# A change to a kernel

A Trainium2 kernel in Tile. Each change is traced through the code before it is run; then its result is given, and at the end why.

## The inputs

From the reference program:

~~~python
kernel_name = 'mk_gnn_ffn_d4_gnn_r16_cf23c2'
~~~

The reference program's inputs, by name, type and shape:

~~~text
x: float32 [625, 512]
src: int32 [10000]
dst: int32 [10000]
edge_weight: float32 [10000]
L0_gnn_W: float32 [512, 512]
L0_gnn_b: float32 [512]
L0_ffn_ln1_g: float32 [512]
L0_ffn_ln1_b: float32 [512]
L0_ffn_Wq: float32 [512, 512]
L0_ffn_bq: float32 [512]
L0_ffn_Wk: float32 [512, 512]
L0_ffn_bk: float32 [512]
L0_ffn_Wv: float32 [512, 512]
L0_ffn_bv: float32 [512]
L0_ffn_Wo: float32 [512, 512]
L0_ffn_bo: float32 [512]
L0_ffn_gate_W: float32 [512, 8]
L0_ffn_gate_b: float32 [8]
L0_ffn_W1: float32 [8, 512, 2048]
L0_ffn_b1: float32 [8, 2048]
L0_ffn_W2: float32 [8, 2048, 512]
L0_ffn_b2: float32 [8, 512]
L1_gnn_W: float32 [512, 512]
L1_gnn_b: float32 [512]
L1_ffn_ln_g: float32 [512]
L1_ffn_ln_b: float32 [512]
L1_ffn_wg_group: float32 [512, 4]
L1_ffn_wg_inner: float32 [4, 512, 8]
L1_ffn_W1: float32 [4, 8, 512, 128]
L1_ffn_b1: float32 [4, 8, 128]
L1_ffn_W2: float32 [4, 8, 128, 512]
L1_ffn_b2: float32 [4, 8, 512]
L1_ffn_gln_g: float32 [4, 512]
L1_ffn_gln_b: float32 [4, 512]
L2_gnn_gate_W: float32 [512, 4]
L2_gnn_gate_b: float32 [4]
L2_gnn_Wl: float32 [4, 2, 512, 512]
L2_gnn_bl: float32 [4, 2, 512]
L2_gnn_Wr: float32 [4, 2, 512, 512]
L2_ffn_W_ih: float32 [4, 2048, 512]
L2_ffn_W_hh: float32 [4, 2048, 512]
L2_ffn_b_ih: float32 [4, 2048]
L2_ffn_b_hh: float32 [4, 2048]
L2_ffn_W_sel: float32 [4, 1536]
L2_ffn_b_sel: float32 [4]
L3_gnn_W1: float32 [512, 1024]
L3_gnn_b1: float32 [1024]
L3_gnn_W2: float32 [1024, 512]
L3_gnn_b2: float32 [512]
L3_ffn_pos_w: float32 [512, 1, 3]
L3_ffn_pos_b: float32 [512]
L3_ffn_qkv_w: float32 [1536, 512]
L3_ffn_qkv_b: float32 [1536]
L3_ffn_wo_w: float32 [512, 512]
L3_ffn_wo_b: float32 [512]
~~~

## The kernel

This version passes the check below. Parts that the changes do not touch are left out, as marked.

~~~python
from contextlib import ExitStack
import concourse.bass as bass
import concourse.tile as tile
from concourse import mybir
from concourse.bass import ds
from concourse._compat import with_exitstack
F32 = mybir.dt.float32
F16 = mybir.dt.float16
BF16 = mybir.dt.bfloat16
I32 = mybir.dt.int32
U32 = mybir.dt.uint32
U16 = mybir.dt.uint16
AF = mybir.ActivationFunctionType
ALU = mybir.AluOpType
AX = mybir.AxisListType
ET = mybir.EngineType
PSUM = bass.MemoryType.PSUM
DRAM = bass.MemoryType.DRAM
N, D, P, NT = 625, 512, 125, 5
KC = D // 128
HALVES = ((0, 313), (313, 312))
EDGES = 10000
EC = EDGES // P
CAP = 32
EPS = 1e-5
NEG = -3.0e38
FAR = -1.0e30
HEADS = 8
STEPS = 25
BLOCKS = N // STEPS
# ... lines 31 to 37 stand in the diff
        nc = tc.nc
        pool = lambda name, bufs, **k: stack.enter_context(tc.tile_pool(name=name, bufs=bufs, **k))
        self.keep = pool("keep", 1)
        self.dram = pool("scratch", 1, space=DRAM)
        self.stack = stack
        self.open_mid("right")
        part = self.keep.tile([128, 1], F32, name="part")
        nc.gpsimd.iota(part, pattern=[[0, 1]], base=0, channel_multiplier=1,
                       allow_small_or_imprecise_dtypes=True)
        self.ident = self.keep.tile([128, 128], F32, name="ident")
        nc.vector.tensor_scalar(self.ident, self.iota[:, :128], part, None, op0=ALU.is_equal)
        self.ones = self.keep.tile([128, 128], F32, name="ones")
        nc.vector.memset(self.ones, 1.0)
        nc.sync.dma_start(self.x, ins["x"].rearrange("(t p) d -> p t d", p=P))
        self.graph = {
            k: self.dram.tile([P, NT, N], F32, name=f"graph_{k}") for k in ("weighted", "mean", "sym")
        }
    def open_mid(self, side):
        self.outer, self.inner = (self.stack.enter_context(ExitStack()) for _ in range(2))
        pool = lambda of, name, bufs: of.enter_context(self.tc.tile_pool(name=name + side, bufs=bufs, side=side))
        self.weights = pool(self.outer, "weights", 3)
        self.small = pool(self.outer, "small", 2)
        mid = pool(self.inner, "mid", 1)
        self.iota = mid.tile([128, N], F32, name="iota")
# ... lines 62 to 64 left out
    def weight(self, src, a, behind=None):
# ... lines 66 to 69 left out
        self.nc.sync.dma_start(v, src)
        return v
    def row_bcast(self, pool, src, n, name, bufs=None):
        t = pool.tile([128, n], F32, name=name, **({"bufs": bufs} if bufs else {}))
        self.nc.scalar.dma_start(t, bass.AP(tensor=src.tensor, offset=src.offset, ap=[[0, 128], [1, n]]))
        return t
    def columns(self, pool, ps, src, n, name):
        rows = self.small.tile([128, 128], F32, name="rows")
        self.nc.scalar.dma_start(rows[:n], src)
        return self.flip(pool, ps, rows, n, name)
    def flip(self, pool, ps, rows, n, name):
        pt = ps.tile([128, 512], F32, name="pt")
        self.nc.tensor.transpose(pt[:, :n], rows[:n], self.ident[:n, :n])
        t = pool.tile([128, n], F32, name=name)
        self.nc.vector.tensor_copy(t, pt[:, :n])
        return t
    def rsqrt(self, out, v, shape):
# ... lines 87 to 92 left out
        nc.vector.tensor_scalar(s, s, -0.5, 1.5, op0=ALU.mult, op1=ALU.add)
        nc.vector.tensor_mul(out, out, s)
    def layernorm(self, dst, src, g=None, b=None, st=None):
        nc = self.nc
        mv = self.small.tile([P, NT, 2], F32, name="ln_mv")
        if st is None:
            st = self.small.tile([P, NT, 6], F32, name="ln_st")
            for t in range(NT):
                nc.vector.bn_stats(st[:, t], src[:, t])
# ... lines 102 to 107 left out
        for t in range(NT):
            if g is None:
                nc.vector.tensor_scalar(dst[:, t], src[:, t], mv[:, t, 0:1], r[:, t:t + 1],
                                        op0=ALU.subtract, op1=ALU.mult)
            else:
                nc.vector.scalar_tensor_tensor(dst[:, t], src[:, t], mv[:, t, 0:1], g[:P], op0=ALU.subtract, op1=ALU.mult)
                nc.vector.scalar_tensor_tensor(dst[:, t], dst[:, t], r[:, t:t + 1], b[:P], op0=ALU.mult, op1=ALU.add)
    def feature_major(self, ps, dst, src):
        nc = self.nc
        for t in range(NT):
            pt = ps.tile([128, 512], F32, name="pt")
            for k in range(KC):
                nc.tensor.transpose(pt[:, k * P:(k + 1) * P], src[:, t, k * 128:(k + 1) * 128],
                                    self.ident[:P, :P])
            self.copy(t, dst[:, :, t * P:(t + 1) * P], pt[:, :KC * P].rearrange("p (k n) -> p k n", k=KC))
    def copy(self, turn, dst, src):
        if turn % 2:
            self.nc.scalar.copy(dst, src)
        else:
            self.nc.vector.tensor_copy(dst, src)
    def top8(self, values, n, pool):
        nc = self.nc
        mx = pool.tile([P, n, 8], F32, name="top_v")
        at = pool.tile([P, n, 8], U32, name="top_i")
        for i in range(n):
            nc.vector.max(mx[:, i], values[:, i])
            nc.vector.max_index(at[:, i], mx[:, i], values[:, i])
        atf = pool.tile([P, n, 8], F32, name="top_f")
        nc.vector.tensor_copy(atf, at)
        return mx, atf
    def one_hot(self, out, atf, i, weight, n):
# ... lines 139 to 141 left out
        nc.vector.tensor_tensor(out, out, weight.to_broadcast([P, n, 8]), ALU.mult)
# ... lines 143 to 150 left out
    def aggregate_T(self, ps, dst, m, h):
        for f in range(KC):
            for i, (n0, w) in enumerate(HALVES):
# ... lines 154 to 157 left out
                self.copy(i, dst[:, f, n0:n0 + w], pa[:, :w])
    def linear(self, out, xT, t, w, start=True, stop=True):
        k_n = w.shape[1]
        for k in range(k_n):
            self.nc.tensor.matmul(out, xT[:, k, t * P:(t + 1) * P], w[:, k, :],
                                  start=start and k == 0, stop=stop and k == k_n - 1)
    def linear_T(self, out, xT, n0, w, wt, c, start=True, stop=True):
        k_n = wt.shape[1]
        for k in range(k_n):
            self.nc.tensor.matmul(out, wt[:, k, c * 128:(c + 1) * 128], xT[:, k, n0:n0 + w],
                                  start=start and k == 0, stop=stop and k == k_n - 1)
    def attention(self, qT, kT, v, wo, scale, topk, finish):
# ... lines 170 to 172 left out
        with ExitStack() as st:
            E = st.enter_context
            work = E(tc.tile_pool(name="att", bufs=2))
# ... lines 176 to 187 left out
            def softmax(i):
# ... lines 189 to 205 left out
                if topk:
# ... lines 207 to 211 left out
                    for x in range(2):
                        nc.vector.scalar_tensor_tensor(p[:, x], rest[:, x], NEG, p[:, x], op0=ALU.is_equal,
                                                       op1=ALU.mult, accum_out=tot[:, x:x + 1])
                nc.vector.reciprocal(rt, tot)
                for x in range(2):
                    if topk or x:
                        nc.scalar.activation(p[:, x], p[:, x], AF.Copy, scale=rt[:, x:x + 1])
                    else:
                        nc.vector.tensor_scalar(p[:, x], p[:, x], rt[:, x:x + 1], None, op0=ALU.mult)
                state[i] = p
                yield
            def transposes(i, x):
# ... lines 224 to 226 left out
                pt = ps.tile([P, 512], F32, name="ptr")
                for k in range(NT):
                    nc.tensor.transpose(pt[:, k * P:(k + 1) * P] if k < 4 else rest_o[:P, x * 128:x * 128 + P],
                                        p[:, x, k * P:(k + 1) * P], self.ident[:P, :P])
                nc.scalar.copy(pT[:, x, :4], pt[:, :4 * P].rearrange("p (k n) -> p k n", k=4))
                if x:
                    dst, src = pT[:, :, 4], rest_o[:P, :256].rearrange("p (x n) -> p x n", x=2)[:, :, :P]
                    if topk:
                        nc.scalar.copy(dst, src)
                    else:
                        nc.vector.tensor_copy(dst, src)
            def pv(i):
                t, c = turns[i]
                _, pT = state.pop(i)
# ... lines 241 to 248 left out
                if topk:
                    nc.scalar.copy(oT[:, c], o)
# ... lines 251 to 281 left out
def graph_and_L0_gnn(C):
    nc, tc, I = C.nc, C.tc, C.ins
    W0, W1 = 512, N - 512
    with ExitStack() as st:
        E = st.enter_context
        pool = E(tc.tile_pool(name="g", bufs=1))
        T = lambda shape, name, dtype=F32: pool.tile(shape, dtype, name=name)
        ints = T([P, 2, EC], "edge_i", I32)
        nc.sync.dma_start(ints[:, 0], I["src"].rearrange("(p c) -> p c", p=P))
# ... lines 291 to 299 left out
        for k in range(2, NT):
            nc.vector.scalar_tensor_tensor(tile_of, ef[:, 0], float(P * k), tile_of, op0=ALU.is_ge, op1=ALU.add)
        nc.vector.scalar_tensor_tensor(place, tile_of, -float(P), ef[:, 0], op0=ALU.mult, op1=ALU.add)
        key = T([P, 3, EC], "key")
        above = T([P, 2, EC], "above")
        for i, bits in enumerate((17, 16)):
            nc.vector.tensor_scalar(above[:, i], C.iota[:P, :EC], 1.0, float(1 << bits), op0=ALU.add, op1=ALU.mult)
        nc.vector.scalar_tensor_tensor(key[:, 0], place, 1024.0, ef[:, 1], op0=ALU.mult, op1=ALU.add)
        nc.vector.tensor_add(key[:, 0], key[:, 0], above[:, 0])
        for i in range(2):
            nc.vector.tensor_tensor(key[:, 1 + i], ew.bitcast(U16)[:, i::2], above[:, 1], ALU.add)
# ... lines 311 to 319 left out
        def sort(t):
            left = [T([P, EC], f"left{t}{j}") for j in range(3)]
            rounds = CAP // 8
            def begin():
                for j in range(3):
                    nc.vector.scalar_tensor_tensor(left[j], tile_of, float(t), key[:, j], op0=ALU.is_equal, op1=ALU.mult)
# ... lines 326 to 330 left out
            def decode():
                nc.vector.scalar_tensor_tensor(late, left[0], 0.5, late, op0=ALU.is_ge, op1=ALU.add)
# ... lines 333 to 336 left out
                nc.vector.tensor_scalar(none[:, t], slots[:, t, 0], 1.0, -2000.0, op0=ALU.is_lt, op1=ALU.mult)
# ... lines 338 to 398 left out
        with tc.If(number > 0):
            with ExitStack() as st2:
# ... lines 401 to 404 left out
                nc.vector.scalar_tensor_tensor(source, ef[:, 0], 1.0, late, op0=ALU.add, op1=ALU.mult)
# ... lines 406 to 433 left out
        xT = T([128, KC, N], "xT")
# ... lines 435 to 438 left out
        def targets(n0, w_):
            pr = ps.tile([128, 512], F32, name="pt")
            for s in range(NT):
                nc.tensor.matmul(pr[:P, :w_], C.ones[:P, :P], count[:, s, n0:n0 + w_],
                                 start=s == 0, stop=s == NT - 1)
            nc.scalar.copy(drow[:, n0:n0 + w_], pr[:P, :w_])
# ... lines 445 to 450 left out
        def symmetric(m, t, sq, col, row):
            nc.vector.scalar_tensor_tensor(m[:, t], count[:, t], col[:, t:t + 1], row, op0=ALU.mult, op1=ALU.mult)
            diag = m[:, t, t * P:(t + 1) * P]
            nc.vector.scalar_tensor_tensor(diag, C.ident[:P, :P], sq[:, t:t + 1], diag, op0=ALU.mult, op1=ALU.add)
        ssq, tsq = T([P, NT], "ssq"), T([P, NT], "tsq")
        def source_row(t):
# ... lines 457 to 459 left out
            nc.vector.tensor_scalar(dg, C.ident[:P, :P], scol[:, t:t + 1], None, op0=ALU.mult)
            pr = ps.tile([128, 512], F32, name="pt")
            nc.tensor.matmul(pr[:P, :P], C.ones[:P, :P], dg, start=True, stop=True)
            nc.scalar.copy(srow[:, t * P:(t + 1) * P], pr[:P, :P])
# ... lines 464 to 466 left out
        def target_col():
            for t in range(NT):
                junk = C.small.tile([P, P], F32, name="junk")
                nc.vector.scalar_tensor_tensor(junk, C.ident[:P, :P], 1.0, trow[:, t * P:(t + 1) * P],
                                               op0=ALU.mult, op1=ALU.mult, accum_out=tcol[:, t:t + 1])
            nc.vector.tensor_mul(tsq, tcol, tcol)
        def turn(t):
            pt = ps.tile([128, 512], F32, name="pt")
            for k in range(KC):
                nc.tensor.transpose(pt[:, k * P:(k + 1) * P], xn[:, t, k * 128:(k + 1) * 128], C.ident[:P, :P])
            nc.scalar.copy(xT[:, :, t * P:(t + 1) * P], pt[:, :KC * P].rearrange("p (k n) -> p k n", k=KC))
        def hidden(t):
            ph = ps.tile([128, 512], F32, name="pt")
            C.linear(ph[:P], xT, t, w)
            nc.vector.tensor_add(h[:, t], ph[:P], bias[:P])
        C.stats = C.small.tile([P, NT, 6], F32, name="ln_st")
        def layer(t):
            po = ps.tile([128, 512], F32, name="pt")
            C.aggregate(po[:P], m0, t, h)
            nc.vector.scalar_tensor_tensor(C.x[:, t], po[:P], 0.0, C.x[:, t], op0=ALU.max, op1=ALU.add)
# ... lines 487 to 510 left out
def L0_ffn(C):
    nc, tc, I = C.nc, C.tc, C.ins
    E8, FF = 8, 2048
    W = lambda name: I["L0_ffn_" + name]
    with ExitStack() as st:
# ... lines 516 to 520 left out
        loaded = {}
        def load(upto):
            for key in parts[len(loaded):upto]:
                e, q, n = key
                src = W(n)[e, :, q * 512:(q + 1) * 512] if n == "W1" else W(n)[e, q * 512:(q + 1) * 512, :]
                w = ring.tile([128, KC, 512], F32, name="ring")
                nc.sync.dma_start(w, src.rearrange("(k p) n -> p k n", p=128))
                loaded[key] = w
        load(RING)
        C.layernorm(xn, C.x, st=C.stats)
        t_tok = pool.tile([P, NT, D], F32, name="t_tok")
        with ExitStack() as st2:
            apool = st2.enter_context(tc.tile_pool(name="aa", bufs=1))
# ... lines 534 to 536 left out
            with tc.tile_pool(name="a_ps", bufs=2, space=PSUM) as ps:
                xT = apool.tile([128, KC, N], F32, name="xT")
                C.feature_major(ps, xT, xn)
# ... lines 540 to 542 left out
                for dst, w, b in ((qT, "Wq", "bq"), (kT, "Wk", "bk")):
                    wt = C.weight(W(w).rearrange("(k p) n -> p k n", p=128), KC)
                    col = C.columns(pool, ps, W(b).rearrange("(c p) -> c p", p=128), KC, "col_" + b)
                    for c in range(KC):
                        for n0, n in HALVES:
                            pq = ps.tile([128, 512], F32, name="pq")
                            C.linear_T(pq[:, :n], xT, n0, n, wt, c)
# ... lines 550 to 553 left out
                for t in range(NT):
                    pv = ps.tile([P, D], F32, name="pv")
                    C.linear(pv, xT, t, wt)
# ... lines 557 to 569 left out
        sel = pool.tile([P, NT, E8], F32, name="sel")
        late = pool.tile([P, NT], F32, name="late")
        most = pool.tile([1, 1], I32, name="most")
        with ExitStack() as st2:
# ... lines 574 to 589 left out
            with tc.tile_pool(name="a_ps3", bufs=2, space=PSUM) as ps:
# ... lines 591 to 595 left out
                for t in range(NT):
                    C.linear(pg[:, t], tT, t, gw)
                pr = pool.tile([P, NT, E8], F32, name="probs")
                nc.vector.tensor_tensor(pr, pg, gb[:P, None, :].to_broadcast([P, NT, E8]), ALU.add)
                mx = pool.tile([P, NT], F32, name="gmax")
                nc.vector.reduce_max(mx, pr, axis=AX.X)
                nc.vector.tensor_tensor(pr, pr, mx[:, :, None].to_broadcast([P, NT, E8]), ALU.subtract)
                nc.scalar.activation(pr, pr, AF.Exp)
                nc.vector.reduce_sum(mx, pr, axis=AX.X)
                nc.vector.reciprocal(mx, mx)
                nc.vector.tensor_tensor(pr, pr, mx[:, :, None].to_broadcast([P, NT, E8]), ALU.mult)
                tv, tf = C.top8(pr, NT, pool)
# ... lines 608 to 620 left out
                nc.vector.scalar_tensor_tensor(slot, tf[:, :, 0], float(SLOTS), rk, op0=ALU.mult, op1=ALU.add)
                nc.vector.scalar_tensor_tensor(slot, late, float(2 * E8 * SLOTS), slot, op0=ALU.mult, op1=ALU.add)
                top = pool.tile([1, 1], F32, name="top")
                nc.vector.tensor_add(base[0:1, 0], base[0:1, NT - 1], pn[0:1, 1, NT - 1])
                nc.vector.reduce_max(top, base[0:1, 0], axis=AX.X)
                nc.vector.tensor_copy(most, top)
                nc.vector.tensor_mul(mx, gv, late)
                nc.vector.tensor_tensor(sel, oh, mx[:, :, None].to_broadcast([P, NT, E8]), ALU.mult)
                for t in range(NT):
                    nc.vector.tensor_scalar(G[:, t], slots, slot[:, t:t + 1], None, op0=ALU.is_equal)
                for h in range(E8 * SLOTS // 512):
                    for k in range(KC):
                        pt = ps.tile([128, 512], F32, name="pt")
                        for t in range(NT):
                            nc.tensor.matmul(pt, t_tok[:, t, k * 128:(k + 1) * 128], G[:, t, h * 512:(h + 1) * 512],
                                             start=t == 0, stop=t == NT - 1)
                        C.copy(k, xg[:, k, h * 512:(h + 1) * 512], pt)
                for t in range(NT):
                    dg = C.small.tile([P, P], F32, name="junk")
                    nc.vector.tensor_scalar(dg, C.ident[:P, :P], slot[:, t:t + 1], None, op0=ALU.mult)
                    pt = ps.tile([128, 512], F32, name="pt")
                    nc.tensor.matmul(pt[:, :P], C.ones[:P], dg, start=True, stop=True)
                    nc.vector.tensor_copy(srow[:, t * P:(t + 1) * P], pt[:, :P])
                b1 = C.columns(pool, ps, W("b1").rearrange("e (c p) -> (e c) p", p=128), 128, "b1")
            work = E2(tc.tile_pool(name="a_work", bufs=2))
# ... lines 646 to 650 left out
            def first(e, q):
                load(parts.index((e, q, "W1")) + 1 + RING)
                w1 = loaded[e, q, "W1"]
# ... lines 654 to 663 left out
            def second(e, q):
                load(parts.index((e, q, "W2")) + 1 + RING)
                hid, w2 = state[e, q], loaded[e, q, "W2"]
# ... lines 667 to 691 left out
            for t in range(NT):
                nc.vector.scalar_tensor_tensor(C.x[:, t], acc[t], gv[:, t:t + 1], C.x[:, t], op0=ALU.mult, op1=ALU.add)
        count = nc.values_load(most, min_val=0, max_val=N, skip_runtime_bounds_check_because="a number of nodes")
        with tc.If(count > SLOTS):
            L0_late(C, pool, tT, sel)
def L0_late(C, pool, tT, sel):
    nc, tc = C.nc, C.tc
    E8 = 8
    W = lambda name: C.ins["L0_ffn_" + name]
    with ExitStack() as st:
# ... lines 702 to 704 left out
        with tc.tile_pool(name="al_ps", bufs=2, space=PSUM) as ps:
# ... lines 706 to 708 left out
            for t in range(NT):
                pt = ps.tile([128, 512], F32, name="pt")
                nc.tensor.transpose(pt[:E8, :P], sel[:, t], C.ident[:P, :P])
                nc.vector.tensor_copy(selT[:, t], pt[:E8, :P])
# ... lines 713 to 719 left out
        for e in range(E8):
# ... lines 721 to 735 left out
            for t in range(NT):
                nc.vector.scalar_tensor_tensor(out[:, t], acc[t], sel[:, t, e:e + 1], out[:, t],
                                               op0=ALU.mult, op1=ALU.add)
        for t in range(NT):
            nc.vector.tensor_add(C.x[:, t], C.x[:, t], out[:, t])
def L1_gnn(C):
    nc, tc, I = C.nc, C.tc, C.ins
    with ExitStack() as st:
# ... lines 744 to 749 left out
        xT = pool.tile([128, KC, N], F32, name="xT")
        C.feature_major(ps, xT, xn)
# ... lines 752 to 754 left out
        for t in range(NT):
            ph = ps.tile([P, D], F32, name="ph")
            C.linear(ph, xT, t, w)
            C.copy(t, h[:, t], ph)
        for t in range(NT):
# ... lines 760 to 763 left out
            nc.vector.scalar_tensor_tensor(y, y, 0.0, xn[:, t], op0=ALU.max, op1=ALU.add)
            nc.gpsimd.tensor_add(C.x[:, t], C.x[:, t], y)
def L1_ffn(C):
    nc, tc, I = C.nc, C.tc, C.ins
    G, EX, NG = 4, 8, 5
    W = lambda name: I["L1_ffn_" + name]
    with ExitStack() as st:
# ... lines 771 to 777 left out
        lg = pool.tile([P, NT, NG, EX], F32, name="lg")
        nc.vector.memset(lg, FAR)
        with tc.tile_pool(name="c_ps", bufs=2, space=PSUM) as ps:
            xT = pool.tile([128, KC, N], F32, name="xT")
            C.feature_major(ps, xT, xin)
# ... lines 783 to 788 left out
            for t in range(NT):
                pg = ps.tile([P, G], F32, name="pg")
                C.linear(pg, xT, t, wg)
                nc.vector.tensor_copy(lg[:, t, G, :G], pg)
                pi = ps.tile([P, G * EX], F32, name="pi")
                C.linear(pi, zT, t, wi.rearrange("p k g e -> p k (g e)"))
                nc.vector.tensor_copy(lg[:, t, :G].rearrange("p g e -> p (g e)"), pi)
            b1 = C.columns(pool, ps, W("b1").rearrange("g e h -> (g e) h"), G * EX, "b1")
        n = NT * NG
        tv, tf = C.top8(lg.rearrange("p t g e -> p (t g) e"), n, pool)
# ... lines 799 to 823 left out
        with tc.tile_pool(name="c_ps1", bufs=2, space=PSUM) as ps:
            for t in range(NT):
                pt = ps.tile([128, 512], F32, name="pt")
                nc.tensor.transpose(pt[:, :P], wide[:, t].rearrange("p g e -> p (g e)"), C.ident[:P, :P])
                C.copy(t, gT[:, t * P:(t + 1) * P], pt[:, :P])
# ... lines 829 to 840 left out
        def first(g, ex):
# ... lines 842 to 849 left out
            src = gates[32 * g + ex:32 * g + ex + 1, :]
            nc.sync.dma_start(iw, bass.AP(tensor=src.tensor, offset=src.offset, ap=[[0, 128], [1, N]]))
# ... lines 852 to 870 left out
        def norm(g):
# ... lines 872 to 885 left out
            for t in range(NT):
                nc.vector.scalar_tensor_tensor(moe[:, t], moe[:, t], mv[:, t, 0:1], gg[:P], op0=ALU.subtract, op1=ALU.mult)
                nc.vector.scalar_tensor_tensor(C.x[:, t], moe[:, t], r[:, t:t + 1], C.x[:, t], op0=ALU.mult, op1=ALU.add)
# ... lines 889 to 894 left out
def L2_gnn(C):
    nc, tc, I = C.nc, C.tc, C.ins
    EX = 4
    W = lambda name: I["L2_gnn_" + name]
    with ExitStack() as st:
# ... lines 900 to 904 left out
        xT = pool.tile([128, KC, N], F32, name="xT")
        aT = pool.tile([128, KC, N], F32, name="aT")
        with tc.tile_pool(name="d_ps", bufs=2, space=PSUM) as ps:
            C.feature_major(ps, xT, xn)
# ... lines 909 to 912 left out
            for t in range(NT):
                C.linear(pg[:, t], xT, t, gw)
            pr = pool.tile([P, NT, 8], F32, name="probs")
            nc.vector.memset(pr, -1.0)
            p4 = pool.tile([P, NT, EX], F32, name="p4")
            nc.vector.tensor_tensor(p4, pg, gb[:P, None, :].to_broadcast([P, NT, EX]), ALU.add)
            mx = pool.tile([P, NT], F32, name="gmax")
            nc.vector.reduce_max(mx, p4, axis=AX.X)
            nc.vector.tensor_tensor(p4, p4, mx[:, :, None].to_broadcast([P, NT, EX]), ALU.subtract)
            nc.scalar.activation(p4, p4, AF.Exp)
            nc.vector.reduce_sum(mx, p4, axis=AX.X)
            nc.vector.reciprocal(mx, mx)
            nc.vector.tensor_tensor(pr[:, :, :EX], p4, mx[:, :, None].to_broadcast([P, NT, EX]), ALU.mult)
            tv, tf = C.top8(pr, NT, pool)
# ... lines 927 to 933 left out
        work = E(tc.tile_pool(name="d_work", bufs=2))
        ps_h = E(tc.tile_pool(name="d_ps_h", bufs=3, space=PSUM))
        ps_o = E(tc.tile_pool(name="d_ps_o", bufs=4, space=PSUM))
        for e in range(EX):
            wl, wr = (C.weight(W(n)[e, 0].rearrange("(k p) n -> p k n", p=128), KC) for n in ("Wl", "Wr"))
            hT = work.tile([128, KC, N], F32, name="hT")
            for c in range(KC):
                for n0, w in HALVES:
                    ph = ps_h.tile([128, 512], F32, name="ph")
                    C.linear_T(ph[:, :w], aT, n0, w, wl, c, stop=False)
                    C.linear_T(ph[:, :w], xT, n0, w, wr, c, start=False)
                    nc.scalar.activation(hT[:, c, n0:n0 + w], ph[:, :w], AF.Relu,
# ... lines 946 to 949 left out
            for t in range(NT):
                po = ps_o.tile([P, D], F32, name="po")
                C.linear(po, hT, t, wl)
                C.copy(t, hw[:, t], po)
            for t in range(NT):
                po = ps_o.tile([P, D], F32, name="po")
                C.linear(po, hT, t, wr, stop=False)
# ... lines 957 to 961 left out
def L2_ffn(C):
    nc, tc, I = C.nc, C.tc, C.ins
    S = 4
    W = lambda name: I["L2_ffn_" + name]
    ORDER = (0, 1, 3, 2)
    gx = C.dram.tile([S, 4, 128, N * 4], F32, name="gx")
    xs = C.dram.tile([1, (N + 1) * ROW], F32, name="xs")
    with ExitStack() as st:
        E = st.enter_context
        px = E(tc.tile_pool(name="e_px", bufs=1, space=PSUM))
        kept = [px.tile([P, D], F32, name=f"x{t}") for t in range(NT - 1)]
        st1 = E(ExitStack())
        pool = st1.enter_context(tc.tile_pool(name="e", bufs=1))
        wp = [pool.tile([128, KC, 3, 4, 3, 128], BF16, name=f"wp{e}") for e in range(S)]
        def load_whh(dst, e, g, s0, n):
            q = ORDER[g]
            nc.sync.dma_start(dst, W("WhhT")[:, e, s0:s0 + n, q * D:(q + 1) * D])
        def split(raw, e, g, s0, s):
            part = lambda i: wp[e][:, s0 + s, i, :, g].rearrange("p j (u r) -> p u j r", r=32)
            left = raw[:, s].rearrange("p (u j r) -> p u j r", u=4, j=4)
            if g == 2:
                nc.vector.tensor_scalar_mul(raw[:, s], raw[:, s], 2.0)
            nc.scalar.copy(part(0), left)
            nc.vector.tensor_tensor(left, left, part(0), ALU.subtract)
            nc.scalar.copy(part(1), left)
            nc.vector.tensor_tensor(part(2), left, part(1), ALU.subtract)
        halves = [(e, g, s0) for e in range(S) for g in range(3) for s0 in (0, 2)]
# ... lines 989 to 995 stand in the diff
                    nc.scalar.copy(kept[t], C.x[:, t])
                C.layernorm(C.x, C.x)
                C.feature_major(ps, xT, C.x)
            C.inner.close()
            st4 = E2(ExitStack())
            praw = st4.enter_context(tc.tile_pool(name="e_raw", bufs=2, side="right"))
# ... lines 1002 to 1009 stand in the diff
            b = praw.tile([64, 2, 128], F32, name="raw")
            for i, name in enumerate(("b_ih", "b_hh")):
                nc.scalar.dma_start(b[:, i], W(name))
            nc.vector.tensor_add(b[:, 0], b[:, 0], b[:, 1])
            pt = ps.tile([128, 512], F32, name="pt")
            nc.tensor.transpose(pt[:, :64], b[:, 0], C.ident[:64, :64])
            bias = p2.tile([128, 64], F32, name="bias")
            nc.vector.tensor_copy(bias, pt[:, :64])
# ... lines 1018 to 1039 stand in the diff
            ps = E2(tc.tile_pool(name="e_ps2", bufs=4, space=PSUM))
            for e in range(S):
                for g, q in enumerate(ORDER):
                    w = C.weight(W("WihT")[e, :, q * 512:(q + 1) * 512].rearrange("(k p) n -> p k n", p=128), KC)
                    turn = e * 4 + g
                    pieces = []
                    for half in halves[turn * 2:turn * 2 + 2]:
                        raw = praw.tile([128, 2, D], F32, name="raw")
                        load_whh(raw, *half, 2)
                        pieces += [(raw, *half, s) for s in range(2)]
                    for n0, n in HALVES:
                        gt = pgt.tile([128, HALVES[0][1], 4], F32, name="gt")
                        for s in range(4):
                            pg = ps.tile([128, 512], F32, name="pg")
                            for k in range(KC):
                                nc.tensor.matmul(pg[:, :n], w[:, k, s * 128:(s + 1) * 128], xT[:, k, n0:n0 + n],
                                                 start=k == 0, stop=k == KC - 1)
                            c = (e * 4 + q) * 4 + s
                            if s % 2:
                                nc.scalar.activation(gt[:, :n, s], pg[:, :n], AF.Identity, scale=2.0 if g == 2 else 1.0,
                                                     bias=(bias_2 if g == 2 else bias)[:, c:c + 1])
                            elif g == 2:
                                nc.vector.tensor_scalar(gt[:, :n, s], pg[:, :n], bias[:, c:c + 1], 2.0, op0=ALU.add, op1=ALU.mult)
                            else:
                                nc.vector.tensor_scalar(gt[:, :n, s], pg[:, :n], bias[:, c:c + 1], None, op0=ALU.add)
                            if s % 2 and pieces:
                                split(*pieces.pop(0))
# ... lines 1067 to 1069 left out
            held = E(tc.tile_pool(name="e_hist", bufs=1, side="right"))
            hist = held.tile([128, N + 1, KC], F32, name="hist")
            x4 = held.tile([P, D], F32, name="x4")
            nc.vector.tensor_copy(x4, kept[-1])
            kept[-1] = x4
        pool = st1.enter_context(tc.tile_pool(name="e2", bufs=1))
        wo = [pool.tile([128, KC, D], F32, name=f"wo{e}") for e in range(S)]
        for e in range(S):
            load_whh(wo[e], e, 3, 0, KC)
        state = st1.enter_context(tc.tile_pool(name="e_state", bufs=1))
        with tc.tile_pool(name="e_ps3", bufs=1, space=PSUM) as ps:
            recurrence(C, state, ps, wp, wo, wsel, gx, xs, hist)
        st1.close()
        C.open_mid("left")
        with tc.tile_pool(name="e_ps4", bufs=3, space=PSUM) as ps:
            for t in range(NT):
                pt = ps.tile([P, D], F32, name="pt")
                for s in range(KC):
                    nc.tensor.transpose(pt[:, s * 128:(s + 1) * 128], hist[:, 1 + t * P:1 + (t + 1) * P, s], C.ident)
                if t < NT - 1:
                    nc.scalar.copy(C.x[:, t], kept[t])
                    kept[t] = C.x[:, t]
                nc.vector.tensor_add(C.x[:, t], kept[t], pt)
def recurrence(C, pool, ps, wp, wo, wsel, gx, xs, hist):
    nc, tc = C.nc, C.tc
    S, FIRST = 4, 6
    t_ = lambda shape, name, dtype=F32: pool.tile(shape, dtype, name=name)
# ... lines 1097 to 1103 stand in the diff
    col = t_([128, 16, 3 * GAP + 1], "col")
    ga, go = t_([128, 12], "ga"), t_([128, 4], "go")
    act4, so = t_([128, 4, 4], "act4"), t_([128, 4], "so")
    c2 = act4[:, 3]
    prod = t_([128, 2, 4], "prod")
    th = t_([128, 4], "th")
    wso = t_([128, KC, 8], "wso")
    mx, ix = t_([1, 8], "mx"), t_([1, 8], "ix", U32)
    pa = ps.tile([128, 384], F32, name="pa")
    po = ps.tile([128, 128], F32, name="po")
    lg = ps.tile([1, 8], F32, name="lg")
    spare = ps.tile([128, 512], F32, name="spare")
    nc.vector.memset(left, 0.0)
# ... lines 1117 to 1124 stand in the diff
    every = range(nums[0], nums[0] + len(nums))
# ... lines 1126 to 1132 stand in the diff
                nc.sync.dma_start(xsb[b % 2], xs[0:1, b * STEPS * ROW:((b + 1) * STEPS + 1) * ROW]))
    fetch(0)
    fetch(1)
    with tc.tile_critical():
        with nc.Block() as block:
# ... lines 1138 to 1144 stand in the diff
            def _(pool):
                with pool.Fori(0, N):
                    pool.wait_ge(sem["dx"], 1)
                    pool.wait_ge(sem["pc"], 1)
                    pool.sem_clear(every)
                    pool.sem_inc(sem["cl"])
                    pool.sem_inc(sem["go"])
                    pool.sem_inc(sem["ga0"])
            @block.tensor
            def _(pe):
                name = lambda k: f"lstm_pe_{k}"
                body = lambda k: nc.body(name(k), valid_engines=[ET.PE])
                cell = pe.alloc_register("lstm_cell")
                guess = pe.alloc_register("lstm_guess")
                def logits():
                    pe.wait_ge(sem["x"], 1)
                    pe.matmul(lg, one, xrow, start=True, stop=False)
                    pe.wait_ge(sem["c"], 1)
                    for s in range(KC):
                        pe.matmul(lg, c2[:, s:s + 1], wsel[:, 1, s], start=False, stop=False)
                    pe.wait_ge(sem["ws"], 1)
                    pe.wait_ge(sem["th"], 1)
                    for s in range(KC):
                        m = pe.matmul(lg, th[:, s:s + 1], wso[:, s], start=False, stop=s == KC - 1)
                    m.then_inc(sem["lg"])
                def turn(e, parts):
                    for k in parts:
                        s, i = divmod(k, 3)
# ... lines 1173 to 1177 left out
                def tree(reg, k, to):
                    pe.br_lt(reg, 2, on_true=name(k + "01"), on_false=name(k + "23"))
                    with body(k + "01"):
                        pe.br_lt(reg, 1, on_true=name(to(0)), on_false=name(to(1)))
                    yield
                    with body(k + "23"):
                        pe.br_lt(reg, 3, on_true=name(to(2)), on_false=name(to(3)))
                    yield
                def guessed(e):
                    with body(f"guess{e}"):
                        logits()
                        pe.wait_ge(sem["hb"], 1)
                        turn(e, range(FIRST))
                        pe.wait_ge(sem["ix"], 1)
                        pe.reg_load(cell, ix[0:1, 0:1]).then_inc(sem["pc"])
# ... lines 1193 to 1197 left out
                        for s in range(KC):
                            for j in range(4):
                                m = pe.matmul(po[32 * j:32 * j + 1].rearrange("p (u r) -> p u r", r=32), left[:, s, 0:1],
                                              wo[e][:, s].rearrange("p (u j r) -> p j u r", u=4, j=4)[:, j],
                                              start=s == 0, stop=s == KC - 1)
                        m.then_inc(sem["o"])
                        pe.br(name("next"))
                def missed(e):
                    with body(f"again{e}"):
                        turn(e, range(FIRST))
                        pe.br(name(f"rest{e}"))
                with pe.Fori(0, N):
                    pe.matmul(spare[:, :256], C.ident, wo[0][:, 0, :256], start=True, stop=True)
                    pe.wait_ge(sem["g"], 1)
                    pe.reg_load(guess, gi[0:1, 0:1])
                    for half in enumerate(tree(guess, "guess", lambda e: f"guess{e}")):
                        for e in (2 * half[0], 2 * half[0] + 1):
                            guessed(e)
                    with body("missed"):
                        again = tree(cell, "again", lambda e: f"again{e}")
                        next(again)
                    for e in (0, 1):
                        missed(e)
                    next(again)
                    for e in (2, 3):
                        missed(e)
                    nc.switch_bb(name("next"))
# ... lines 1225 to 1232 stand in the diff
                    act.activation(so, go, AF.Sigmoid).then_inc(sem["so"])
                    act.wait_ge(sem["c"], 1)
                    act.activation(th, c2, AF.Tanh, scale=0.5).then_inc(sem["th"])
            @block.vector
            def _(dve):
                wait = lambda k, n=1: dve.wait_ge(sem[k], n)
                def index():
                    wait("lg")
# ... lines 1241 to 1251 stand in the diff
                dve.memset(hT, 0.0).then_inc(sem["hb"])
                index()
                for b in range(BLOCKS):
                    if b >= 2:
                        dve.wait_ge(loaded[b % 2], 32 * (b // 2))
                    gxs = gxb[b % 2].rearrange("p (e g) u c -> p e g u c", e=S)
                    with dve.Fori(0, STEPS) as u:
                        wait("ix").then_inc(sem["dx"])
                        cell = nc.values_load(ix[0:1, 0:1], engines=(ET.DVE,), min_val=0, max_val=S - 1,
                                              skip_runtime_bounds_check_because="the argmax of four")
# ... lines 1262 to 1270 stand in the diff
                        dve.reduce_sum(ga, col[:, :12, ::GAP], axis=AX.X).then_inc(sem["ga"])
                        wait("o")
                        dve.transpose(col[:, 12:, :32], po.rearrange("p (s r) -> p s r", r=32)).then_inc(sem["to"])
                        wait("ifg")
                        dve.scalar_tensor_tensor(prod, act4[:, 0:2], 1.0, act4[:, 2:4], op0=ALU.add, op1=ALU.mult
                                                 ).then_inc(sem["pr"])
                        wait("to")
                        dve.tensor_tensor(go, col[:, 12:, 0], col[:, 12:, 3 * GAP], ALU.add).then_inc(sem["ao"])
                        wait("pr")
                        dve.scalar_tensor_tensor(c2, prod[:, 1], 0.5, prod[:, 0], op0=ALU.mult, op1=ALU.add
                                                 ).then_inc(sem["c"])
                        wait("so")
                        dve.tensor_tensor(wso, wsel[:, 0], so[:, :, None].to_broadcast([128, KC, 8]), ALU.mult
                                          ).then_inc(sem["ws"])
                        wait("th")
                        dve.tensor_tensor(hT, th, so, ALU.mult).then_inc(sem["h"])
                        wait("h")
                        dve.tensor_tensor(r1, hT, upper[:, :, 0], ALU.subtract).then_inc(sem["r"])
                        wait("r")
# ... lines 1290 to 1299 stand in the diff
    W = lambda name: I["L3_gnn_" + name]
    K2 = 8
    with ExitStack() as st:
        E = st.enter_context
        pool = E(tc.tile_pool(name="f", bufs=1))
        ps = E(tc.tile_pool(name="f_ps", bufs=2, space=PSUM))
        m = C.load_graph(pool, "sym")
        xn = pool.tile([P, NT, D], F32, name="xn")
        C.layernorm(xn, C.x)
        part = lambda n, j: (W(n)[:, j * 512:(j + 1) * 512] if n == "W1" else W(n)[j * 512:(j + 1) * 512, :]
                             ).rearrange("(k p) n -> p k n", p=128)
        w1 = [C.weight(part("W1", j), KC, xn[0:1, NT - 1, 0:1]) for j in range(2)]
        w2 = [C.weight(part("W2", 0), KC, xn[0:1, NT - 1, 0:1])]
        aT = pool.tile([128, KC, N], F32, name="aT")
        C.aggregate_T(ps, aT, m, xn)
        b1 = C.columns(pool, ps, W("b1").rearrange("(c p) -> c p", p=128), K2, "b1")
        b2 = C.row_bcast(pool, W("b2"), D, "b2")
        hT = pool.tile([128, K2, N], F32, name="hT")
        for j in range(2):
            for c in range(4):
                for n0, w in HALVES:
                    ph = ps.tile([128, 512], F32, name="pa")
                    C.linear_T(ph[:, :w], aT, n0, w, w1[j], c)
                    nc.scalar.activation(hT[:, j * 4 + c, n0:n0 + w], ph[:, :w], AF.Relu,
                                         bias=b1[:, j * 4 + c:j * 4 + c + 1])
        w2.append(C.weight(part("W2", 1), KC))
        hw = pool.tile([P, NT, D], F32, name="hw")
        for t in range(NT):
            po = ps.tile([P, D], F32, name="po")
            C.linear(po, hT[:, 0:4], t, w2[0], stop=False)
            C.linear(po, hT[:, 4:8], t, w2[1], start=False)
            C.copy(t, hw[:, t], po)
        for t in range(NT):
# ... lines 1333 to 1336 left out
            nc.vector.scalar_tensor_tensor(C.x[:, t], y, 0.0, C.x[:, t], op0=ALU.max, op1=ALU.add)
def L3_ffn(C):
    nc, tc, I = C.nc, C.tc, C.ins
    W = lambda name: I["L3_ffn_" + name]
    with ExitStack() as st:
# ... lines 1342 to 1346 left out
        with tc.tile_pool(name="h_ps", bufs=2, space=PSUM) as ps:
# ... lines 1348 to 1352 left out
            xT = pool.tile([128, KC, N], F32, name="xT")
            C.feature_major(ps, xT, xn)
# ... lines 1355 to 1359 left out
            for k in range(KC):
                y, x = yT[:, k], xT[:, k]
                nc.vector.tensor_scalar(y, x, pw[:, k, 1:2], pb[:, k:k + 1], op0=ALU.mult, op1=ALU.add)
                nc.vector.scalar_tensor_tensor(y[:, 1:], x[:, :N - 1], pw[:, k, 0:1], y[:, 1:],
                                               op0=ALU.mult, op1=ALU.add)
                nc.vector.scalar_tensor_tensor(y[:, :N - 1], x[:, 1:], pw[:, k, 2:3], y[:, :N - 1],
                                               op0=ALU.mult, op1=ALU.add)
# ... lines 1367 to 1377 left out
            for t in range(NT):
                pv = ps.tile([P, D], F32, name="pv")
                C.linear(pv, yT, t, w)
# ... lines 1381 to 1391 left out
def kernel_body(ctx: ExitStack, tc: tile.TileContext, ins, out: bass.AP):
    C = Ctx(tc, ins, out, ctx)
# ... lines 1394 to 1428 left out
~~~

## The check

Each version is built for the chip and then run in the instruction-level simulator with its race detector on. The run must end, and the outputs must be finite and agree with the reference within bounds. A version can fail by a data race, a semaphore race, a deadlock, NaN or inf, wrong values, a read of memory that it has not written, or a refusal by the build. The simulator fills memory that was never written with NaN and refuses most reads of bytes that still belong to an earlier tile. Tile gives a tile its slot at its first write; tiles of one tag take their slots in the order in which the code first writes them, while other ready work may be reordered; a deadlock over slots is found when the kernel is built.

## Change 1, to the kernel above

~~~diff
--- before.py
+++ after.py
@@ -31,7 +31,8 @@
 SLOTS = 128
 RING = 5
 GAP = 11
-ROW = 12
+ROW = 8
+KEPT = 0.4
 class Ctx:
     def __init__(self, tc, ins, out, stack):
         self.tc, self.nc, self.ins, self.out = tc, tc.nc, ins, out
@@ -989,7 +990,9 @@
         with ExitStack() as st2:
             E2 = st2.enter_context
             p2 = E2(tc.tile_pool(name="e_in", bufs=1))
-            xT = p2.tile([128, KC, N], F32, name="xT")
+            x_1 = p2.tile([128, KC, N + 1], F32, name="xT")
+            nc.vector.memset(x_1[:, :, 0:1], 0.0)
+            xT = x_1[:, :, 1:]
             kept.append(p2.tile([P, D], F32, name="x4"))
             with tc.tile_pool(name="e_ps", bufs=2, space=PSUM) as ps:
                 for t in range(NT):
@@ -1002,8 +1005,10 @@
             pgt = E2(tc.tile_pool(name="e_gt", bufs=2))
             st3 = E2(ExitStack())
             ps = st3.enter_context(tc.tile_pool(name="e_ps1", bufs=2, space=PSUM))
-            wx = pool.tile([128, KC, 8], F32, name="wx")
+            wx = p2.tile([128, KC, 8], F32, name="wx")
             nc.scalar.dma_start(wx, W("WselT")[:, 8:12])
+            wx_1 = p2.tile([128, KC, 8], F32, name="wx_1")
+            nc.vector.tensor_scalar_mul(wx_1, wx, -KEPT)
             wsel = pool.tile([128, 2, 4, 8], F32, name="wsel")
             nc.scalar.dma_start(wsel.rearrange("p a s e -> p (a s) e"), W("WselT")[:, 0:8])
             nc.vector.tensor_scalar_mul(wsel[:, 1], wsel[:, 1], 0.5)
@@ -1018,22 +1023,18 @@
             bias_2 = p2.tile([128, 64], F32, name="bias_2")
             nc.vector.tensor_scalar_mul(bias_2, bias, 2.0)
             sel = p2.tile([P, NT, ROW], F32, name="sel")
-            nc.vector.memset(sel, 0.0)
-            top, at = p2.tile([P, NT, 8], F32, name="top"), p2.tile([P, NT, 8], U32, name="at")
-            bsel = p2.tile([128, 8], F32, name="bsel")
-            nc.vector.memset(bsel, FAR)
+            bsel = p2.tile([128, 2, S], F32, name="bsel")
             src = W("b_sel")
-            nc.scalar.dma_start(bsel[:, :S], bass.AP(tensor=src.tensor, offset=src.offset, ap=[[0, 128], [1, S]]))
+            nc.scalar.dma_start(bsel[:, 0], bass.AP(tensor=src.tensor, offset=src.offset, ap=[[0, 128], [1, S]]))
+            nc.vector.tensor_scalar_mul(bsel[:, 1], bsel[:, 0], 1.0 - KEPT)
             for t in range(NT):
                 pt = ps.tile([128, 512], F32, name="pt")
-                C.linear(pt[:P, :8], xT, t, wx)
-                nc.vector.tensor_add(sel[:, t, :8], pt[:P, :8], bsel[:P])
+                C.linear(pt[:P, :S], xT, t, wx[:, :, :S])
+                C.linear(pt[:P, S:2 * S], xT, t, wx[:, :, :S], stop=False)
+                C.linear(pt[:P, S:2 * S], x_1, t, wx_1[:, :, :S], start=False)
+                nc.vector.tensor_add(sel[:, t], pt[:P, :ROW], bsel[:P].rearrange("p a e -> p (a e)"))
             nc.vector.memset(sel[0:1, 0, 0:1], 0.0)
-            nc.vector.memset(sel[0:1, 0, 1:8], FAR)
-            for t in range(NT):
-                nc.vector.max(top[:, t], sel[:, t, :8])
-                nc.vector.max_index(at[:, t], top[:, t], sel[:, t, :8])
-            nc.vector.tensor_copy(sel[:, :, 8], at[:, :, 0])
+            nc.vector.memset(sel[0:1, 0, 1:S], FAR)
             nc.scalar.dma_start(xs[0, :N * ROW].rearrange("(t p e) -> p t e", p=P, e=ROW), sel)
             nc.scalar.dma_start(xs[:, N * ROW:], sel[0:1, 0])
             st3.close()
@@ -1097,7 +1098,7 @@
     gxb = [t_([128, S * 4, STEPS, 4], f"gxb{i}") for i in range(2)]
     xsb = [t_([1, (STEPS + 1) * ROW], f"xsb{i}") for i in range(2)]
     xrow = t_([1, 8], "xrow")
-    gi = t_([1, 1], "gi", U32)
+    gl, gm, gi = t_([1, 8], "gl"), t_([1, 8], "gm"), t_([1, 8], "gi", U32)
     left = t_([128, KC, 2 * GAP + 1], "left")
     hT, r1, r2 = (left[:, :, k * GAP] for k in range(3))
     upper = left.bitcast(BF16)[:, :, 1::2]
@@ -1117,8 +1118,10 @@
     nc.vector.memset(act4, 0.0)
     nc.vector.memset(pa, 0.0)
     nc.vector.memset(po, 0.0)
+    nc.vector.memset(xrow, FAR)
+    nc.vector.memset(gl, FAR)
     one = C.ones[0:1, 0:1]
-    names = "g x lg mx ix dx pc gs a ta ga ifg o to ao pr c so ws th h r hb".split()
+    names = "gl gm g x lg mx ix dx pc gs a ta ga ifg o to ao pr c so ws th h r hb".split()
     sem = {k: nc.alloc_semaphore(f"lstm_{k}") for k in names}
     nums = [getattr(v, "num", v) for v in sem.values()]
     assert nums == list(range(nums[0], nums[0] + len(nums))), nums
@@ -1126,7 +1129,7 @@
     for k in ("cl", "go", "ga0"):
         sem[k] = nc.alloc_semaphore(f"lstm_{k}")
     loaded = [nc.alloc_semaphore(f"lstm_dma{i}") for i in range(2)]
-    free = [nc.alloc_semaphore(f"lstm_free{i}") for i in range(2)]
+    free = [[nc.alloc_semaphore(f"lstm_free_{k}{i}") for k in ("dve", "act")] for i in range(2)]
     def fetch(b):
         return (nc.sync.dma_start(gxb[b % 2].rearrange("p a u c -> p a (u c)"),
                                   gx[:, :, :, b * STEPS * 4:(b + 1) * STEPS * 4].rearrange("s q p f -> p (s q) f")),
@@ -1138,7 +1141,8 @@
             @block.sync
             def _(sync):
                 for b in range(2, BLOCKS):
-                    sync.wait_ge(free[b % 2], b // 2)
+                    for f in free[b % 2]:
+                        sync.wait_ge(f, b // 2)
                     for d in fetch(b):
                         d.then_inc(loaded[b % 2], 16)
             @block.gpsimd
@@ -1225,8 +1229,15 @@
                 logits()
             @block.scalar
             def _(act):
-                for _ in range(N):
+                for n in range(N):
+                    b, u = divmod(n, STEPS)
+                    if b >= 2 and u == 0:
+                        act.wait_ge(loaded[b % 2], 32 * (b // 2))
                     act.wait_ge(sem["ga0"], 1).then_inc(sem["ga0"], -1)
+                    act.copy(xrow[:, :S], xsb[b % 2][:, (u + 1) * ROW:(u + 1) * ROW + S]).then_inc(sem["x"])
+                    m = act.copy(hist[:, n], hT)
+                    if u == STEPS - 1 and b < BLOCKS - 2:
+                        m.then_inc(free[b % 2][1])
                     act.wait_ge(sem["ga"], 1)
                     act.activation(act4[:, 0:3].rearrange("p g s -> p (g s)"), ga, AF.Tanh, scale=0.5).then_inc(sem["ifg"])
                     act.wait_ge(sem["ao"], 1)
@@ -1241,11 +1252,8 @@
                     dve.max(mx, lg).then_inc(sem["mx"])
                     wait("mx")
                     dve.max_index(ix, mx, lg).then_inc(sem["ix"])
-                def of_inputs(b, u):
-                    row = xsb[b % 2]
-                    dve.tensor_copy(gi, row[:, ds(u * ROW + 8, 1)]).then_inc(sem["g"])
-                    dve.tensor_copy(xrow, row[:, ds(u * ROW, 8)]).then_inc(sem["x"])
-                of_inputs(0, 0)
+                dve.memset(gi.bitcast(F32), 0.0).then_inc(sem["g"])
+                dve.tensor_copy(xrow[:, :S], xsb[0][:, :S]).then_inc(sem["x"])
                 dve.memset(c2, 0.0).then_inc(sem["c"])
                 dve.memset(wso, 0.0).then_inc(sem["ws"])
                 dve.memset(th, 0.0).then_inc(sem["th"])
@@ -1262,9 +1270,13 @@
                         wait("go").then_inc(sem["go"], -1)
                         dve.tensor_copy(col[:, :, 3 * GAP], gxs[:, ds(cell, 1), :, ds(u, 1), :].rearrange("p a g u c -> p (a g) (u c)")
                                         ).then_inc(sem["gs"])
-                        of_inputs(b, u + 1)
+                        dve.scalar_tensor_tensor(gl[:, :S], lg[:, :S], KEPT, xsb[b % 2][:, ds(u * ROW + ROW + S, S)], op0=ALU.mult, op1=ALU.add
+                                                 ).then_inc(sem["gl"])
+                        wait("gl")
+                        dve.max(gm, gl).then_inc(sem["gm"])
+                        wait("gm")
+                        dve.max_index(gi, gm, gl).then_inc(sem["g"])
                         wait("gs")
-                        dve.tensor_copy(hist[:, ds(u + b * STEPS, 1)].rearrange("p a k -> p (a k)"), hT)
                         wait("a")
                         dve.transpose(col[:, :12, :32], pa.rearrange("p (b r) -> p b r", r=32)).then_inc(sem["ta"])
                         wait("ta")
@@ -1290,10 +1302,10 @@
                         dve.tensor_tensor(r2, r1, upper[:, :, GAP], ALU.subtract).then_inc(sem["hb"])
                         index()
                     if b < BLOCKS - 2:
-                        dve.drain().then_inc(free[b % 2])
+                        dve.drain().then_inc(free[b % 2][0])
                 dve.tensor_copy(hist[:, N], hT)
         nc.gpsimd.drain()
-        for k in list(sem.values()) + loaded + free:
+        for k in list(sem.values()) + loaded + free[0] + free[1]:
             nc.gpsimd.sem_clear(k)
 def L3_gnn(C):
     nc, tc, I = C.nc, C.tc, C.ins
~~~

### Trace

1. Hunks in order.
- Constants: `ROW` 12→8, new `KEPT = 0.4`.
- `L2_ffn` input: `x_1` is [128, KC, 626] with column 0 zeroed, and `xT` is its view from column 1.
- `wx` moves from `pool` to `p2`. `wx_1 = -KEPT*wx` is new.
- `sel` is [P, NT, 8] and `bsel` is [128, 2, 4]. Three linears write bank `pt`, columns 0:4 and 4:8. The top/at index is removed.
- `recurrence`: tiles `gl`, `gm`, `gi` are [1, 8]. `xrow` and `gl` get a FAR memset. Semaphores `gl` and `gm` are new.
- `free` becomes pairs (dve, act), and sync waits for both.
- Scalar engine: waits `loaded`, copies `xrow` (inc `x`) and copies `hist`.
- Vector engine: the prologue is a `gi` memset plus an `xrow` copy. In the loop, `gl` is made from PSUM `lg` and `xsb`, then max and max_index inc `g`. The `hist` copy is gone.
- The final clear list gains the new semaphores.

2. Shifted inputs. `x_1[:, k, t*125:(t+1)*125]` holds x at n-1, because x_n sits at column n+1. For n=0 it is the zeroed column; for t=4 it reads columns 500..624 of 626. `xT` covers 625 columns. Every column has a writer: the memset for 0 and `feature_major` for 1..625.

3. Could the second `start` in bank `pt` damage columns 0:4? The first group ends with `stop` before the second opens. `first_mm` clears bits, not data, as the Trainium skill's PSUM page says. Columns 4:8 then accumulate `wx` and `wx_1` terms, with start=False on the latter. The add of [125, 8] with `bsel` flattened to 8 matches `sel[:, t]`, so the shapes agree.

4. Sizes of `xs`. It has 626*8 = 5008 elements. Fetch b=24 reads 4800..5008. In a row of 208, ACT reads (u+1)*8 .. +4, last 200:204. DVE reads u*8+12 .. +4, last 204:208. Both stay inside. The last row is `sel[0:1, 0]`, eight written finite values.

5. Does the guess need to be exact? PE branches through `guess{e}` on `gi`, with `missed`/`again` bodies keyed on `cell`. `gl[4:8]` stays FAR, so the index is below 4. `gi` starts as zero bits. The branch that picks `missed` is in lines left out; a wrong guess was already provided for by those bodies.

6. `xrow`, first trips. DVE fills 0:4 and incs `x` to 1; 4:8 hold FAR. PE waits `x`, reads `xrow`, later waits `ix`, and its reg_load incs `pc`. Pool waits `dx` and `pc`, clears, then incs `ga0`. ACT writes `xrow` only after `ga0`, hence after PE's read. The new `x` increment is after the clear and PE had already passed its old `x` wait. Trips 1, 300 and 624 repeat this.

7. `hist` on ACT. Is `hT` stable? DVE wrote `hT` and waited `h` before the `dx` increment, so `ga0` implies the write landed. The next `hT` write comes after `wait("so")` and `wait("th")`, both incremented by later ACT instructions; ScalarE is strict FIFO. Trip 0 reads the memset zero. `hist[:, n]` for 0..624 from ACT and 625 from DVE are disjoint.

8. `xsb` reuse. For b=0 the DVE `drain` incs `free[0][0]`, and the ACT `hist` copy at u=24 incs `free[0][1]` after the `xrow` copy of the same trip on a FIFO engine. Sync waits 1 for b=2. `b < BLOCKS - 2` holds for both. ACT waits `loaded` at 32*(b//2), the same value as DVE: two DMAs of 16 each.

9. `gl` and `gm` counts. Both are 0 after the clear, become 1, and DVE waits for each before its next `dx`. `names` starts with them, so `every` spans them. `g`: PE waits it at the loop head before `pc`, so the clear follows the wait.

10. The new PSUM read: `scalar_tensor_tensor(gl[:, :S], lg[:, :S], ...)`. It has one PSUM tensor input and one SBUF input, which is legal. RAW: DVE passed `wait("lg")` in `index()`. WAR: who next writes `lg`? In the loop PE writes it in `logits()` after `pe.wait_ge(sem["g"], 1)`. `g` is incremented by `max_index`, which follows `wait("gl")` and `wait("gm")`, so the read is finished. That closes trips 0 to 623.

11. Last trip, n=624. After `nc.switch_bb(name("next"))` the very next line, outside the `Fori`, is `logits()`. There is no `g` wait there. Its first instructions are `pe.wait_ge(sem["x"], 1)` and `pe.matmul(lg, one, xrow, start=True)`. Before the change, `x` came from DVE and DVE did not read `lg` in the loop body outside `index()`. Now `x` comes from ACT: `ga0` → `act.copy(xrow...)` → `x`. The chain behind `ga0` is `dx` and `pc`, both before DVE's `wait("go")` and therefore before its read of `lg`.

12. Does something else on PE order it? The printed PE waits in trip 624 are `g`, `x`, `c`, `ws`, `th`, `hb` and `ix`, all from work before this pool clear. The final `logits()` waits `c` and `th` only after its first matmul. The rest turn and the `wo` matmuls take time but do not put PE behind DVE's read. Lines 1173-1177 and 1193-1197 are left out; nothing printed shows DVE signalling between the `lg` read and that point except `gl`, `gm`, `g` and later semaphores, and no printed PE wait uses them there. So DVE's read of `lg` and PE's write of the same bytes in the same bank are unordered.

13. Remaining places. The `gxb` read stays under DVE's own `free` semaphore. `wx` in `p2` is used only inside `st2`. Growth of the SBUF tiles is a few dozen bytes. The final clear runs after the block and `nc.gpsimd.drain()`.

14. Weighing. Everything closes except the tail: after the loop, `x` alone guards the first write of `lg`, and `x` no longer carries DVE's progress. Values would usually be right, since PE has many matmuls first, but a detector that follows orderings should report a race between the DVE read and the PE write of `lg`. No deadlock or space fault stands ahead of it. The forecast is a data race, with doubt only from the left-out PE lines.

Verdict before the run: it fails with a data race (chance of passing: 24 in 100).

### Result

The version failed with a data race.

~~~text
PsumBankConflict: PSUM bank conflict (core 0): PE WRITE(lg_16322) and the earlier DVE READ(lg_16322) both use PSUM bank 6, partitions 0-31, and nothing orders them: the earlier instruction is DVE instruction #11581 and engine PE is only synchronized with DVE instructions through #11579.
Prior Instruction I-23660 : DVE TensorScalarPtr out=[dt.float32@gl_16306_set:[[8, 1], [1, 4]]] in=[dt.float32@lg_16322_set:[[8, 1], [1, 4]], 0.4, dt.float32@xsb0_16303_set:R[DVE_tmp_33249][[208, 1], [1, 4]]] op0=AluOpType.mult reverse0=False op1=AluOpType.add reverse1=False apply_transpose=False is_tensor_scalar_addr=False is_scalar_tensor_tensor=True is_tensor_tensor_scan=False negate_second_output=False  update:S[lstm_gl]++1
Current Instruction I-16897 :  PE Matmult wait:S[lstm_x]>=1 out=[dt.float32@lg_16322_set:[[8, 1], [1, 8]]] in=[dt.float32@xrow_16305_set:[[8, 1], [1, 8]], dt.float32@ones_76_set:[[128, 1], [1, 1]]] start_tensor_calc=True stop_tensor_calc=False tile_size=(32, 32) tile_position=(0, 0) 
~~~

## Trying a fix

Steps 11 and 12 found this. I-16897 is the post-loop `logits()` matmul, waiting only on `lstm_x`; I-23660, DVE #11581, is trip 624's read of `lg`, while PE is synchronized only through #11579. The tail needs the `g` wait that heads every trip.

~~~diff
--- before.py
+++ after.py
@@ -1227,4 +1227,5 @@
                         missed(e)
                     nc.switch_bb(name("next"))
+                pe.wait_ge(sem["g"], 1)
                 logits()
             @block.scalar
~~~

DVE raises `g` in trip 624 after waiting for `gl`, so the new wait puts the read of `lg` before PE's write. That `g` needs nothing from the final `logits()`, so no cycle forms. The final clear, after the block, follows this wait. What remains is a fault behind the first one or a left-out PE line; neither looks likely. Chance of passing: 90 in 100.

The patched version passed the check.

The passing run confirms that the tail's missing wait was the fault and that no second one stood behind it in the check; the patched version was not run on a chip. The patch cures the fault with a real order: PE now waits for DVE's `g` of trip 624. It gives up only the overlap of the final `logits()` with that trip's guess, and keeps all of change 1.

## Why change 1 failed

The deciding rule comes from the message: two engines on one PSUM bank and the same partitions need an order. Before change 1, `x` came from DVE itself, after its last read of `lg` before that write, so the `x` wait covered that read; change 1 adds a later read of `lg`, for `gl`, and `x` from ACT does not cover it.

The Trainium skill's PSUM page agrees, and adds that an overlap on the chip raises `PSUM_COLLISION` and can spoil the read. So the chip is exposed too; whether the two overlap in time there is not run.

The trace in hindsight. The trace's forecast was right. Step 11 decided it, after step 10 had closed trips 0 to 623. The runs settle the doubt of step 12, which rested on the left-out PE lines: no hidden wait covers the read, and the patched version passes with the wait added.

Step 13 is false in "Growth of the SBUF tiles is a few dozen bytes". By printed shapes, before padding, per partition, nothing grows overall: `e_state` changes by 92 - 832 = -740 bytes, `p2` by 16 + 128 + 128 - 80 - 320 = -128, and `pool` loses 128 with `wx`. This does not touch the verdict. Step 5 also leaned on left-out lines for how `missed` is chosen.

To carry over. When an increment moves to another engine, or an engine gains a read of PSUM, check every later access by another engine to that bank and quadrant, including the copy of the code after the loop, for a wait that carries the reader's progress.
